# A change to a kernel

A Trainium2 kernel in raw Bass. Each change is traced through the code before it is run; then its result is given, and at the end why.

## The inputs

From the reference program:

~~~python
kernel_name = 'mk_gnn_preln_d2_gnn_r8_a18b32'
~~~

The reference program's inputs, by name, type and shape:

~~~text
x: float32 [6250, 64]
src: int32 [200000]
dst: int32 [200000]
edge_attr_16: float32 [200000, 16]
L0_gnn_msg_w: float32 [3, 144, 64]
L0_gnn_msg_b: float32 [3, 64]
L0_gnn_upd_w: float32 [3, 128, 64]
L0_gnn_upd_b: float32 [3, 64]
L1_gnn_W1: float32 [64, 128]
L1_gnn_b1: float32 [128]
L1_gnn_W2: float32 [128, 64]
L1_gnn_b2: float32 [64]
L1_gnn_t: float32 [1]
~~~

## The kernel

This version passes the check below. Parts that the changes do not touch are left out, as marked.

~~~python
from contextlib import ExitStack
import concourse.bass as bass
from concourse import mybir
P = 128
N = 6250
D = 64
ED = 16
E = 200000
LAYERS = 3
H1 = 128
NT = -(-N // P)
NP = NT * P
K = 4
UE = P * K
TURNS = -(-E // (2 * UE * 4))
# ... lines 16 to 22 stand in the diff
NG = len(GROUPS)
START_ROWS = EP + NP
# ... lines 25 to 31 left out
I32 = mybir.dt.int32
# ... lines 33 to 35 left out
AX = mybir.AxisListType
# ... lines 37 to 41 left out
def build(nc, x, src, dst, dst_before, dst_last, attr, msg_w, msg_b, upd_w, upd_b, w1, b1, w2, b2, t, out):
    with ExitStack() as ctx:
        def sb(name, shape, dt=F32):
            return ctx.enter_context(nc.sbuf_tensor(name, shape, dt))
        def ps(name):
            return [ctx.enter_context(nc.psum_tensor(f"{name}{i}", [P, 512], F32)) for i in range(2)]
        def sem(name):
            return ctx.enter_context(nc.semaphore(name))
        table = nc.dram_tensor("table", (NP, D), F32).ap()
# ... lines 51 to 60 stand in the diff
        ab = big[:, :].rearrange("p (c f) -> p c f", c=NT)
        res = sb("res", [P, NT, D])
        G = sb("G", [P, 4, K, 2, D])
        V = sb("V", [P, 2, K, 2, D])
        At = sb("At", [2 * ED, 2, UE])
        So = sb("So", [P, 2, 2 * K * 2 * D])
        afill = sb("afill", [P, 2, UE])
        pre = sb("pre", [P, 2, UE])
# ... lines 69 to 79 stand in the diff
        b2_row = sb("b2_row", [1, D])
# ... lines 81 to 87 stand in the diff
        row_i = sb("row_i", [P, NT], I32)
        upto = sb("upto", [P, NT])
        before = sb("before", [P, NT])
        has = sb("has", [P, NT])
        cross = sb("cross", [P, NT])
# ... lines 93 to 106 stand in the diff
        zero_col = sb("zero_col", [1, 1])
        psN, psB, psV, psS = ps("psN"), ps("psB"), ps("psV"), ps("psS")
        HB = NT * D
        def run_max(r, a, b):
            return big[:, r * HB + a:r * HB + b]
        def logit(r):
            return big[:, r * HB + 520:r * HB + 520 + UE]
        def expo(r):
            return big[:, r * HB + 1040:r * HB + 1040 + 2 * UE]
        def weighted(r):
            return big[:, r * HB + 2064:r * HB + 2064 + UE]
        psM = psB + psN
        def update_columns(g):
# ... lines 120 to 125 stand in the diff
            return (i, j - 1) if j > 0 else (i - 1, 3)
        x_loaded = sem("x_loaded")
        dst_loaded = sem("dst_loaded")
        last_loaded = sem("last_loaded")
        zero_ready = sem("zero_ready")
        cleared = sem("cleared")
        consts_ready = sem("consts_ready")
# ... lines 133 to 146 left out
        var_ready = sem("var_ready")
        std_ready = sem("std_ready")
        h_ready = sem("h_ready")
        table_weights_in = sem("table_weights_in")
        edge_weights_in = sem("edge_weights_in")
        upd_weights_in = sem("upd_weights_in")
        mlp_loaded = sem("mlp_loaded")
        tab_turned = sem("tab_turned")
        tab_copied = sem("tab_copied")
        tab_mult = sem("tab_mult")
        ab_ready = sem("ab_ready")
# ... lines 158 to 162 left out
        pe_turn = sem("pe_turn")
# ... lines 164 to 179 left out
        seam_loaded = sem("seam_loaded")
        seam_spread = sem("seam_spread")
        masked = sem("masked")
        agg_ready = sem("agg_ready")
# ... lines 184 to 190 stand in the diff
        carry_ready = sem("carry_ready")
        max_ready = sem("max_ready")
        fall_ready = sem("fall_ready")
        ln_step = sem("ln_step")
        diff_ready = sem("diff_ready")
        exp_ready = sem("exp_ready")
# ... lines 197 to 205 stand in the diff
        fin_copied = sem("fin_copied")
        fin_hidden = sem("fin_hidden")
# ... lines 208 to 216 left out
        max_u = maxima.rearrange("f (u e) -> u f e", e=UE)
# ... lines 218 to 223 left out
        block = ctx.enter_context(nc.Block())
        @block.sync
# ... lines 226 to 232 stand in the diff
            sp.dma_start(b1_col[:, :], b1.rearrange("(p a) -> p a", a=1)).then_inc(mlp_loaded, 16)
            sp.dma_start(b2_row[:, :], b2.rearrange("(a n) -> a n", a=1)).then_inc(mlp_loaded, 16)
            sp.dma_start(t_col[:, :], t.partition_broadcast(P)).then_inc(mlp_loaded, 16)
# ... lines 236 to 238 left out
            for h in range(2):
                for q in range(4):
                    a, w = q * (HALF // 4), HALF // 4
                    sp.dma_start(keep[D * h:D * h + D, a:a + w],
                                 keep_d[h * HALF + a:h * HALF + a + w].partition_broadcast(D)).then_inc(keep_loaded, 16)
# ... lines 244 to 249 left out
            def load_idx(w, i, j):
# ... lines 251 to 270 stand in the diff
                    for j in range(4):
# ... lines 272 to 277 left out
                        for h in range(2):
# ... lines 279 to 285 stand in the diff
                round_edges(l)
            round_edges(LAYERS - 1)
            for g, (c0, n) in enumerate(GROUPS):
                sp.wait_ge(msg_ready, g + 1)
                sp.dma_start(table_v[:, c0:c0 + n, :], ab[:, c0:c0 + n, 0:D]).then_inc(table_stored, 16)
            with sp.Fori(0, TURNS) as i:
                for j in range(4):
                    load_idx((i + LAYERS * TURNS) * 4 + j, i, j)
            W = (LAYERS + 1) * UNITS
# ... lines 295 to 310 stand in the diff
            sp.wait_ge(out_stored, 16 * NG)
        @block.gpsimd
        def _(pool):
            pool.iota(node_i[:, :], pattern=[[1, NT]], base=0, channel_multiplier=NT).then_inc(ids_ready, 1)
            pool.memset(ident[:, :], 0.0).then_inc(ids_ready, 1)
            pool.wait_ge(ids_ready, 2)
            pool.affine_select(out=ident[:, :], in_=ident[:, :], compare_op=ALU.not_equal, fill=1.0, base=0,
                               pattern=[[-1, P]], channel_multiplier=1).then_inc(consts_ready, 1)
            pool.wait_ge(rows_found, 1)
            dst_rows = dst.rearrange("(a b) -> a b", b=ROW)
            for c in range(NT):
# ... lines 322 to 328 stand in the diff
            pool.wait_ge(index_ready, 2)
            pool.wait_ge(cleared, 16 * 2)
            for r in range(2):
                pool.wait_ge(max_stored[r], 16)
                pool.wait_ge(s_stored[r], 32)
            def fetch(w, j):
                pool.wait_ge(idx_ready[j], (w - j) * 4 + 16)
                pool.sem_inc(pool_turn, 1)
# ... lines 337 to 342 left out
            def round_edges(l):
# ... lines 344 to 363 left out
                for g, (c0, n) in enumerate(GROUPS):
                    for c in range(c0, c0 + n):
                        pool.indirect_dma_start(
                            out=nodes[:, c, D:2 * D], out_offset=None, in_=sums,
                            in_offset=bass.IndirectOffsetOnAxis(ap=end_i[:, c:c + 1], axis=0)).then_inc(agg_got[g], 16)
# ... lines 369 to 371 left out
            pool.wait_ge(table_stored, 16 * NG * (LAYERS + 1))
            with pool.Fori(0, TURNS) as i:
                for j in range(4):
                    fetch((i + LAYERS * TURNS) * 4 + j, j)
            W = (LAYERS + 1) * UNITS
# ... lines 377 to 383 stand in the diff
                        out=ab[:, c, :], out_offset=None, in_=numden,
                        in_offset=bass.IndirectOffsetOnAxis(ap=end_i[:, c:c + 1], axis=0)).then_inc(agg_got[g], 16)
# ... lines 386 to 391 stand in the diff
                act.dma_start(clear_v[:, 8 * q:8 * q + 8, :], zeros.broadcast_to([P, 8, ZW])).then_inc(s, 16)
            for s in (m_ready, so_ready, logit_ready, pen_ready, exp_ready):
                act.sem_inc(s, CREDIT)
            act.wait_ge(var_ready, 1)
            nc.scalar.activation(std[:, :], var[:, :], ACT.Sqrt).then_inc(std_ready, 1)
            def columns(turned, copied, bank, tile, base, g, used=None):
                n = GROUPS[g][1]
                rows = D if tile is table_columns else P
                act.wait_ge(turned, base + g + 1)
                if g >= 2:
                    act.wait_ge(used, base + g - 1)
                nc.scalar.activation(tile(g)[0:rows, 0:n * P], bank[g % 2][0:rows, 0:n * P], ACT.Copy).then_inc(copied, 1)
# ... lines 404 to 410 stand in the diff
                        w, r = (l * TURNS + i) * 4 + j, j % 2
                        act.wait_ge(pre_ready, done(w))
                        act.wait_ge(s_ready, freed(w, 2))
                        nc.scalar.activation(m[:, r, :], pre[:, r, :], ACT.Relu).then_inc(m_ready, 1)
# ... lines 415 to 417 left out
                        nc.scalar.activation(rows, psS[r][:, :].rearrange("p (k h f) -> p k h f", k=K, h=2),
                                             ACT.Copy).then_inc(so_ready, 1)
# ... lines 420 to 439 stand in the diff
                v, r = i * 4 + j, j % 2
                act.wait_ge(b_ready, done(v + LAYERS * UNITS))
                act.wait_ge(diff_ready, freed(v, 2))
                nc.scalar.activation(logit(r), psM[j][:, :], ACT.Copy, scale=t_col[:, 0:1]).then_inc(logit_ready, 1)
                nc.scalar.activation(pre[:, r, :], keep[:, bass.ds(v * UE, UE)], ACT.Copy,
                                     scale=FAR, bias=-FAR).then_inc(pen_ready, 1)
            def middle(i, j):
                v, r = i * 4 + j, j % 2
# ... lines 448 to 454 stand in the diff
                act.wait_ge(s_turned, done(w))
                store_slot(w, j)
                rows = So[:, r, :].rearrange("p (h k q f) -> p q k h f", h=2, k=K, q=2)
                for q, bank in ((0, psS[r]), (1, psV[r])):
                    ins = nc.scalar.activation(rows[:, q], bank[:, :].rearrange("p (k h f) -> p k h f", k=K, h=2), ACT.Copy)
                ins.then_inc(so_ready, 1)
# ... lines 461 to 470 left out
            front(0, 0)
            turn(0, first=True)
            with act.Fori(1, TURNS - 1) as i:
                turn(i)
# ... lines 475 to 481 stand in the diff
                if g >= 2:
                    act.wait_ge(fin_mult, g - 1)
                nc.scalar.activation(m[:, g % 2, 0:n * P], psB[g % 2][:, 0:n * P], ACT.Relu, bias=b1_col[:, 0:1])\
                    .then_inc(fin_relu, 1)
        @block.tensor
        def _(pe):
            for s in (v_turned, b_ready, s_turned):
                pe.sem_inc(s, CREDIT)
            pe.wait_ge(consts_ready, 1)
            def turn_nodes(turned, copied, bank, base, g):
                c0, n = GROUPS[g]
                if g >= 2:
                    pe.wait_ge(copied, base + g - 1)
# ... lines 495 to 524 stand in the diff
                pe.wait_ge(edge_weights_in, l * 32 + 32)
                pe.wait_ge(ab_ready, l * NG + NG)
                pe.sem_inc(pe_turn, 1)
                with pe.Fori(0, TURNS) as i:
                    for j in range(4):
# ... lines 530 to 532 left out
                        for k in range(K):
                            ins = pe.transpose(by_k(psV[r][:, :], k), V[:, r, k].rearrange("p h f -> p (h f)"), ident[:, :])
# ... lines 535 to 539 left out
                        for k in range(K):
                            ins = pe.matmul(by_k(psB[r][:, :], k), G[:, j, k].rearrange("p h f -> p (h f)"), ident[:, :],
                                            start=False, stop=(k == K - 1))
                        ins.then_inc(b_ready, 1)
                        pe.wait_ge(s_ready, done(w))
                        pe.wait_ge(so_ready, freed(w, 2))
                        for k in range(K):
                            ins = pe.transpose(psS[r][:, k * P:(k + 1) * P], by_k(sT[:, r, :], k), ident[:, :])
# ... lines 548 to 554 stand in the diff
                    if s == 1:
# ... lines 556 to 576 stand in the diff
                pe.wait_ge(weighted_ready, freed(v, 4))
                pe.wait_ge(logit_ready, freed(v, 4))
                for k in range(K):
                    ins = pe.transpose(by_k(psM[j][:, :], k), G[:, j, k].rearrange("p h f -> p (h f)"), ident[:, :])
                ins.then_inc(b_ready, 1)
            def back(i, j):
# ... lines 583 to 585 left out
                for tile, bank in ((sT, psS[r]), (afill, psV[r])):
                    for k in range(K):
                        ins = pe.transpose(bank[:, k * P:(k + 1) * P], by_k(tile[:, r, :], k), ident[:, :])
# ... lines 589 to 598 stand in the diff
            pe.wait_ge(mlp_loaded, 80)
            for g, (c0, n) in enumerate(GROUPS):
                if g == 0:
                    pe.wait_ge(agg_ready, LAYERS * NG + 1)
                    turn_nodes(fin_turned, fin_copied, psN, 0, 0)
                if g + 1 < NG:
                    pe.wait_ge(agg_ready, LAYERS * NG + g + 2)
# ... lines 606 to 614 left out
                for c in range(n):
                    o = psV[g % 2][:, c * D:(c + 1) * D]
                    pe.matmul(o, m[:, g % 2, c * P:(c + 1) * P], w2_sb[:, :], start=True, stop=False)
                    ins = pe.matmul(o, ones[0:1, :], b2_row[0:1, :], start=False, stop=True)
                ins.then_inc(fin_mult, 1)
        @block.vector
        def _(dve):
            steps = [0]
            def step(ins):
                steps[0] += 1
                ins.then_inc(v_step, 1)
# ... lines 626 to 633 stand in the diff
                dve.sem_inc(s, CREDIT)
            dve.wait_ge(dst_loaded, 32)
            nc.vector.tensor_tensor(big[:, 4096:4096 + KEEP_W // 4].bitcast(U8), big[:, 0:KEEP_W].bitcast(I32),
                                    big[:, 2048:2048 + KEEP_W].bitcast(I32), ALU.is_equal).then_inc(keep_ready, 1)
            dve.wait_ge(ids_ready, 2)
            step(nc.vector.tensor_copy(node_f[:, :], node_i[:, :]))
# ... lines 640 to 646 stand in the diff
            nc.vector.tensor_copy(row_i[:, :], row_f[:, :]).then_inc(rows_found, 1)
            def layer_norm(last):
                def wide(a):
                    return a[:, :].unsqueeze(2).broadcast_to([P, NT, D])
                lo, hi = nodes[:, :, 0:D], nodes[:, :, D:2 * D]
# ... lines 652 to 654 left out
                step(nc.vector.tensor_tensor(hi, lo, lo, ALU.mult))
                step(nc.vector.tensor_reduce(var[:, :], hi, AX.X, ALU.add))
                nc.vector.tensor_scalar(var[:, :], var[:, :], 1.0 / D, EPS_LN, ALU.mult, ALU.add).then_inc(var_ready, 1)
                dve.wait_ge(std_ready, last)
# ... lines 659 to 674 stand in the diff
                                           op0=ALU.mult, op1=ALU.add).then_inc(upto_ready, 1)
            dve.wait_ge(bounds_loaded, 16)
            dve.wait_ge(upto_ready, 1)
            tt, ts = nc.vector.tensor_tensor, nc.vector.tensor_scalar
# ... lines 679 to 686 left out
            step(ts(mean[:, :], before[:, :], float(HALF), None, ALU.is_lt))
            step(ts(tmp[:, :], upto[:, :], float(HALF), None, ALU.is_gt))
            step(tt(cross[:, :], mean[:, :], tmp[:, :], ALU.mult))
            step(nc.vector.scalar_tensor_tensor(out=tmp[:, :], in0=before[:, :], scalar=-float(HALF), in1=cross[:, :],
# ... lines 691 to 696 stand in the diff
            nc.vector.tensor_copy(seam_i[:, :], seam_all[:, :]).then_inc(index_ready, 1)
            def tiles(a, c0, n):
                return a[:, c0:c0 + n].unsqueeze(2).broadcast_to([P, n, D])
# ... lines 700 to 707 stand in the diff
                dve.wait_ge(keep_loaded, 128)
                dve.wait_ge(reset, l * 2 + 2)
                dve.sem_inc(dve_turn, 1)
                with dve.Fori(0, TURNS) as i:
                    for j in range(4):
# ... lines 713 to 715 left out
                        nc.vector.tensor_tensor_scan(afill[:, r, :], kept, psV[r][:, :], afill[:, 1 - r, UE - 1:UE],
                                                     ALU.mult, ALU.add).then_inc(filled, 1)
                        dve.wait_ge(filled, done(w))
                        dve.wait_ge(b_ready, done(w))
                        nc.vector.tensor_tensor(pre[:, r, :], afill[:, r, :], psB[r][:, :], ALU.add).then_inc(pre_ready, 1)
                        dve.wait_ge(m_ready, done(w))
                        dve.wait_ge(s_turned, freed(w, 2))
                        nc.vector.tensor_tensor_scan(sT[:, r, :], kept, m[:, r, :], sT[:, 1 - r, UE - 1:UE],
                                                     ALU.mult, ALU.add).then_inc(s_ready, 1)
# ... lines 725 to 731 stand in the diff
                agg = nodes[:, c0:c0 + n, D:2 * D]
                dve.wait_ge(agg_got[g], l * (16 * n) + 16 * n)
# ... lines 734 to 762 stand in the diff
                step(tt(hi, lo, lo, ALU.mult))
                step(nc.vector.tensor_reduce(vg, hi, AX.X, ALU.add))
                ts(vg, vg, 1.0 / D, EPS_LN, ALU.mult, ALU.add).then_inc(var_ready, 1)
            def norm_end(g):
                c0, n = GROUPS[g]
                lo = nodes[:, c0:c0 + n, 0:D]
                dve.wait_ge(std_ready, g + 2)
                step(nc.vector.reciprocal(std[:, c0:c0 + n], std[:, c0:c0 + n]))
                step(tt(lo, lo, tiles(std, c0, n), ALU.mult))
# ... lines 772 to 785 stand in the diff
            step(nc.vector.memset(afill[:, 1, UE - 1:UE], 0.0))
            def front(i, j):
                v, r = i * 4 + j, j % 2
                dve.wait_ge(max_stored[r], i * 32 + 16 * (j // 2) + 16)
                nc.vector.tensor_copy(run_max(r, 0, 1), run_max(1 - r, UE, UE + 1)).then_inc(carry_ready, 1)
                dve.wait_ge(carry_ready, done(v))
                dve.wait_ge(logit_ready, done(v))
                dve.wait_ge(pen_ready, done(v))
                nc.vector.tensor_tensor_scan(run_max(r, 1, UE + 1), pre[:, r, :], logit(r), run_max(r, 0, 1),
                                             ALU.add, ALU.max).then_inc(max_ready, 1)
                dve.wait_ge(max_ready, done(v))
                tt(expo(r)[:, 0:UE], run_max(r, 0, UE), run_max(r, 1, UE + 1), ALU.subtract).then_inc(fall_ready, 1)
                tt(expo(r)[:, UE:2 * UE], logit(r), run_max(r, 1, UE + 1), ALU.subtract)
                dve.wait_ge(fall_ready, done(v))
                tt(expo(r)[:, 0:UE], expo(r)[:, 0:UE], pre[:, r, :], ALU.add).then_inc(diff_ready, 1)
            def back(i, j):
# ... lines 802 to 809 left out
                nc.vector.tensor_tensor_scan(sT[:, r, :], expo(r)[:, 0:UE], weighted(r),
                                             sT[:, 1 - r, UE - 1:UE], ALU.mult, ALU.add).then_inc(s_ready, 1)
                dve.wait_ge(den_ready, done(v))
                dve.wait_ge(s_ready, done(w))
            def turn(i, last=False):
                for j in range(4):
                    if not (last and j == 3):
                        front(*after(i, j))
                    back(i, j)
            front(0, 0)
# ... lines 820 to 849 stand in the diff
                tt(nodes[:, c0:c0 + n, 0:D], nodes[:, c0:c0 + n, 0:D], num, ALU.add).then_inc(agg_ready, 1)
                if g >= 2:
                    dve.wait_ge(fin_mult, g - 1)
                    tt(res[:, c0 - 8:c0 - 4, :], res[:, c0 - 8:c0 - 4, :],
                       psV[g % 2][:, 0:4 * D].rearrange("p (c f) -> p c f", c=4), ALU.add).then_inc(fin_done, 1)
# ... lines 855 to 887 left out
~~~

## The check

Each version is built for the chip and then run in the instruction-level simulator with its race detector on. The run must end, and the outputs must be finite and agree with the reference within bounds. A version can fail by a data race, a semaphore race, a deadlock, NaN or inf, wrong values, a read of memory that it has not written, or a refusal by the build. The simulator fills memory that was never written with NaN and refuses most reads of bytes that still belong to an earlier tile.

## Change 1, to the kernel above

~~~diff
--- before.py
+++ after.py
@@ -16,7 +16,7 @@
 UNITS = 4 * TURNS
 HALF = UNITS * UE
 EP = 2 * HALF
-ROW = 512
+ROW = 256
 ROWS = EP // ROW
 KEEP_W = EP // P
 GROUPS = [(c, min(4, NT - c)) for c in range(0, NT, 4)]
@@ -51,10 +51,9 @@
         start_rows = nc.dram_tensor("start_rows", (START_ROWS, D), F32).ap()
         sums = nc.dram_tensor("sums", (EP, D), F32).ap()
         numden = nc.dram_tensor("numden", (EP, 2 * D), F32).ap()
-        maxima = nc.dram_tensor("maxima", (D, HALF), F32).ap()
+        maxima = nc.dram_tensor("maxima", (2 * D, HALF), F32).ap()
         keep_d = nc.dram_tensor("keep_d", (EP,), U8).ap()
         bounds_d = nc.dram_tensor("bounds_d", (NP + 1,), F32).ap()
-        seam_max_d = nc.dram_tensor("seam_max_d", (2, D), F32).ap()
         keep = sb("keep", [P, HALF], U8)
         nodes = sb("nodes", [P, NT, 2 * D])
         big = sb("big", [P, NT * 2 * D])
@@ -69,11 +68,11 @@
         m = sb("m", [P, 2, UE])
         sT = sb("sT", [P, 2, UE])
         idx = sb("idx", [P, 4, 2 * K], I32)
-        wij = sb("wij", [D, 2 * D])
+        wtab = sb("wtab", [D, 3 * D])
         wc = sb("wc", [2 * ED, 2 * D])
         wu = sb("wu", [2 * D, D])
-        mb_row = sb("mb_row", [1, 2 * D])
-        ub_row = sb("ub_row", [1, D])
+        mb_all = sb("mb_all", [P, 2 * D])
+        ub_col = sb("ub_col", [D, 1])
         w1_sb = sb("w1_sb", [D, H1])
         w2_sb = sb("w2_sb", [H1, D])
         b1_col = sb("b1_col", [H1, 1])
@@ -81,7 +80,8 @@
         t_col = sb("t_col", [P, 1])
         ident = sb("ident", [P, P])
         ones = sb("ones", [1, P])
-        ones_w = pre[:, 1, 0:ROWS]
+        def row_wide(tile):
+            return tile[:, :, :].rearrange("p r e -> p (r e)")[:, 0:ROWS]
         node_i = sb("node_i", [P, NT], I32)
         node_f = sb("node_f", [P, NT])
         row_f = sb("row_f", [P, NT])
@@ -93,14 +93,13 @@
         tmp = sb("tmp", [P, NT])
         start_i = sb("start_i", [P, NT], I32)
         end_i = sb("end_i", [P, NT], I32)
-        seam_part = sb("seam_part", [P, 2])
-        seam_all = sb("seam_all", [P, 2])
-        seam_i = sb("seam_i", [P, 2], I32)
+        seam_part = sb("seam_part", [P, 3])
+        seam_all = sb("seam_all", [P, 3])
+        seam_i = sb("seam_i", [P, 3], I32)
         seam_row = sb("seam_row", [P, D])
-        seam_sum = sb("seam_sum", [P, 2 * D])
-        seam_max = G[:, 1].rearrange("p k h f -> p (k h) f")[:, 0:2, :]
-        seam_col = sb("seam_col", [D, 1])
-        seam_f = G[:, 0].rearrange("p k h f -> p (k h) f")[:, 0:3, :]
+        seam_sum = sb("seam_sum", [P, D])
+        seam_part0, seam_part1, seam_max, seam_f = (
+            G[0:1, j].rearrange("p k h f -> p (k h) f")[:, 0:2, :] for j in range(4))
         mean = sb("mean", [P, NT])
         var = sb("var", [P, NT])
         std = sb("std", [P, NT])
@@ -120,6 +119,8 @@
             return V[:, g % 2].rearrange("p k h f -> p (k h f)")
         def table_columns(g):
             return afill[:, g % 2, :]
+        def table_bank(g, c):
+            return (psS, psV)[c // 2][g % 2]
         def after(i, j):
             return (i, j + 1) if j < 3 else (i + 1, 0)
         def ahead(i, j):
@@ -184,7 +185,8 @@
         upd_turned = sem("upd_turned")
         upd_copied = sem("upd_copied")
         upd_mult = sem("upd_mult")
-        upd_done = sem("upd_done")
+        x_kept = sem("x_kept")
+        identity_copied = sem("identity_copied")
         msg_ready = sem("msg_ready")
         logit_ready = sem("logit_ready")
         pen_ready = sem("pen_ready")
@@ -197,9 +199,10 @@
         weighted_ready = sem("weighted_ready")
         den_ready = sem("den_ready")
         max_stored = [sem(f"max_stored{j}") for j in range(2)]
-        seam_col_got = sem("seam_col_got")
-        seam_cols_stored = sem("seam_cols_stored")
-        seam_max_loaded = sem("seam_max_loaded")
+        seam_parts_in = sem("seam_parts_in")
+        seam_joined = sem("seam_joined")
+        seam_patched = sem("seam_patched")
+        res_ready = sem("res_ready")
         seam_diff = sem("seam_diff")
         seam_exp = sem("seam_exp")
         fin_turned = sem("fin_turned")
@@ -226,7 +229,7 @@
         def _(sp):
             sp.dma_start(big[:, 0:KEEP_W].bitcast(I32), dst.rearrange("(p e) -> p e", p=P)).then_inc(dst_loaded, 16)
             sp.dma_start(big[:, 2048:2048 + KEEP_W].bitcast(I32), dst_before.rearrange("(p e) -> p e", p=P)).then_inc(dst_loaded, 16)
-            sp.dma_start(pre[:, 0, 0:ROWS].bitcast(I32), dst_last.partition_broadcast(P)).then_inc(last_loaded, 16)
+            sp.dma_start(row_wide(pre).bitcast(I32), dst_last.partition_broadcast(P)).then_inc(last_loaded, 16)
             sp.dma_start(res[:, :, :], x_v).then_inc(x_loaded, 16)
             sp.dma_start(w1_sb[:, :], w1).then_inc(mlp_loaded, 16)
             sp.dma_start(w2_sb[:, :], w2).then_inc(mlp_loaded, 16)
@@ -251,20 +254,20 @@
                 sp.wait_ge(b_ready, freed(w, 4))
                 sp.dma_start(idx[:, j, :], src_u[i * 4 + j]).then_inc(idx_ready[j], 16)
             def table_weights(l):
-                sp.dma_start(wij[:, 0:D], msg_w[l, 0:D, :]).then_inc(table_weights_in, 16)
-                sp.dma_start(wij[:, D:2 * D], msg_w[l, D:2 * D, :]).then_inc(table_weights_in, 16)
-                sp.dma_start(mb_row[:, 0:D], msg_b[bass.ds(l, 1), :]).then_inc(table_weights_in, 16)
+                sp.dma_start(wtab[:, 0:D], msg_w[l, 0:D, :]).then_inc(table_weights_in, 16)
+                sp.dma_start(wtab[:, D:2 * D], msg_w[l, D:2 * D, :]).then_inc(table_weights_in, 16)
+                sp.dma_start(mb_all[:, 0:D], msg_b[bass.ds(l, 1), :].broadcast_to([P, D])).then_inc(table_weights_in, 16)
             def round_edges(l):
                 sp.wait_ge(tab_mult, l * NG + NG)
                 sp.dma_start(wc[0:ED, 0:D], msg_w[l, 2 * D:2 * D + ED, :]).then_inc(edge_weights_in, 16)
                 sp.dma_start(wc[ED:2 * ED, D:2 * D], msg_w[l, 2 * D:2 * D + ED, :]).then_inc(edge_weights_in, 16)
                 sp.dma_start(wu[:, :], upd_w[l, :, :]).then_inc(upd_weights_in, 16)
-                sp.dma_start(ub_row[:, :], upd_b[bass.ds(l, 1), :]).then_inc(upd_weights_in, 16)
-                if not isinstance(l, int):
-                    table_weights(l + 1)
+                sp.dma_start(ub_col[:, :], upd_b[bass.ds(l, 1), :].rearrange("a f -> f a")).then_inc(upd_weights_in, 16)
                 for g, (c0, n) in enumerate(GROUPS):
                     sp.wait_ge(ab_ready, l * NG + g + 1)
                     sp.dma_start(table_v[:, c0:c0 + n, :], ab[:, c0:c0 + n, D:2 * D]).then_inc(table_stored, 16)
+                if not isinstance(l, int):
+                    table_weights(l + 1)
                 sp.wait_ge(seam_got, l * 16 + 16)
                 sp.dma_start(start_rows[HALF:HALF + 1, :], seam_row[0:1, :]).then_inc(seam_stored, 16)
                 with sp.Fori(0, TURNS) as i:
@@ -279,7 +282,7 @@
                             sp.dma_start(V[:, j % 2, :, h, :], start_u[h, i * 4 + j]).then_inc(v_ready[j % 2], 16)
                 for r in range(2):
                     sp.wait_ge(s_stored[r], l * (64 * TURNS) + (64 * TURNS + 32))
-                sp.dma_start(seam_sum[:, 0:D], sums[HALF - 1, :].partition_broadcast(P)).then_inc(seam_loaded, 16)
+                sp.dma_start(seam_sum[:, :], sums[HALF - 1, :].partition_broadcast(P)).then_inc(seam_loaded, 16)
             sp.wait_ge(v_step, WEIGHTS_CLEAR)
             table_weights(0)
             with sp.Fori(0, LAYERS - 1) as l:
@@ -295,16 +298,16 @@
             for r in range(2):
                 sp.wait_ge(s_stored[r], 32 * (1 + W // 2))
                 sp.wait_ge(max_stored[r], 16 * (1 + UNITS // 2))
-            sp.dma_start(seam_sum[:, :], numden[HALF - 1, :].partition_broadcast(P)).then_inc(seam_loaded, 16)
             column = sp.value_load(seam_i[0:1, 1:2], min_val=0, max_val=HALF - 1)
-            sp.dma_start(seam_col[:, :], maxima[:, bass.ds(column, 1)],
-                         allow_slow_non_contiguous=True).then_inc(seam_col_got, 16)
-            sp.dma_start(seam_max_d[0, :].rearrange("(f a) -> f a", a=1),
-                         run_max(1, UE, UE + 1)[0:D, :]).then_inc(seam_cols_stored, 16)
-            sp.wait_ge(seam_col_got, 16)
-            sp.dma_start(seam_max_d[1, :].rearrange("(f a) -> f a", a=1), seam_col[:, :]).then_inc(seam_cols_stored, 16)
-            sp.wait_ge(seam_cols_stored, 32)
-            sp.dma_start(seam_max[:, :, :], seam_max_d.partition_broadcast(P)).then_inc(seam_max_loaded, 16)
+            last_row = numden[HALF:EP, :][bass.ds(column, 1), :].rearrange("a (q f) -> a q f", q=2)
+            sp.dma_start(seam_part0, numden[HALF - 1:HALF, :].rearrange("a (q f) -> a q f", q=2)).then_inc(seam_parts_in, 16)
+            sp.dma_start(seam_part1, last_row).then_inc(seam_parts_in, 16)
+            sp.dma_start(seam_max[:, 0, :], maxima[0:D, HALF - 1:HALF].rearrange("f a -> a f"),
+                         allow_slow_non_contiguous=True).then_inc(seam_parts_in, 16)
+            sp.dma_start(seam_max[:, 1, :], maxima[D:2 * D, bass.ds(column, 1)].rearrange("f a -> a f"),
+                         allow_slow_non_contiguous=True).then_inc(seam_parts_in, 16)
+            sp.wait_ge(seam_joined, 1)
+            sp.dma_start(last_row, seam_part1).then_inc(seam_patched, 16)
             for g, (c, n) in enumerate(GROUPS):
                 sp.wait_ge(fin_done, g + 1)
                 sp.dma_start(out_v[:, c:c + n, :], res[:, c:c + n, :]).then_inc(out_stored, 16)
@@ -322,7 +325,7 @@
                 if c >= 4:
                     pool.wait_ge(row_counted, c - 3)
                 pool.indirect_dma_start(
-                    out=G[:, c % 4].rearrange("p k h f -> p (k h f)").bitcast(I32), out_offset=None, in_=dst_rows,
+                    out=G[:, c % 4].rearrange("p k h f -> p (k h f)")[:, 0:ROW].bitcast(I32), out_offset=None, in_=dst_rows,
                     in_offset=bass.IndirectOffsetOnAxis(ap=row_i[:, c:c + 1], axis=0)).then_inc(row_got[c % 4], 16)
             pool.wait_ge(seam_parts, 1)
             pool.partition_all_reduce(seam_all[:, :], seam_part[:, :], P, bass.bass_isa.ReduceOp.add).then_inc(seam_reduced, 1)
@@ -377,7 +380,7 @@
             for r in range(2):
                 pool.wait_ge(s_stored[r], 32 * (1 + W // 2))
                 pool.wait_ge(max_stored[r], 16 * (1 + UNITS // 2))
-            pool.wait_ge(seam_cols_stored, 32)
+            pool.wait_ge(seam_patched, 16)
             for g, (c0, n) in enumerate(GROUPS):
                 for c in range(c0, c0 + n):
                     pool.indirect_dma_start(
@@ -386,6 +389,9 @@
         @block.scalar
         def _(act):
             act.wait_ge(zero_ready, 1)
+            act.wait_ge(last_loaded, 16)
+            act.wait_ge(dst_loaded, 32)
+            act.wait_ge(x_loaded, 16)
             zeros = So[:, :, :].rearrange("p r f -> p (r f)")[:, 0:ZW].unsqueeze(1)
             for q in range(8):
                 s = s_stored[q % 2] if q < 4 else max_stored[q % 2] if q < 6 else cleared
@@ -404,7 +410,7 @@
             def store_slot(w, j):
                 act.wait_ge(s_stored[j % 2], (w - j) * 16 + 32 * (j // 2) + 32)
             for g in range(NG):
-                columns(tab_turned, tab_copied, psV, table_columns, 0, g, tab_mult)
+                columns(tab_turned, tab_copied, psN, table_columns, 0, g, tab_mult)
             def round_edges(l):
                 with act.Fori(0, TURNS) as i:
                     for j in range(4):
@@ -420,20 +426,40 @@
                         act.wait_ge(so_ready, done(w))
                         for h in range(2):
                             act.dma_start(sums_u[h, i * 4 + j], So[:, r, h * K * D:(h + 1) * K * D]).then_inc(s_stored[r], 16)
+            def update_and_table(l, g):
+                n = GROUPS[g][1]
+                act.wait_ge(upd_mult, l * NG + g + 1)
+                if g >= 2:
+                    act.wait_ge(tab_mult, l * NG + (NG + g - 1))
+                nc.scalar.activation(table_columns(g)[0:D, 0:n * P], psB[g % 2][0:D, 0:n * P], ACT.Relu,
+                                     bias=ub_col[:, 0:1]).then_inc(tab_copied, 1)
+            def keep_rows(l, g):
+                c0, n = GROUPS[g]
+                act.wait_ge(tab_mult, l * NG + (NG + g + 1))
+                for a in range(0, n, 2):
+                    b = min(2, n - a)
+                    ins = nc.scalar.activation(
+                        nodes[:, c0 + a:c0 + a + b, 0:D],
+                        table_bank(g, a)[:, 0:3 * D * b].rearrange("p (c f) -> p c f", c=b)[:, :, 2 * D:3 * D], ACT.Copy)
+                ins.then_inc(x_kept, 1)
             with act.Fori(0, LAYERS - 1) as l:
                 round_edges(l)
                 for s in range(NG + 2):
                     if s < NG:
                         columns(upd_turned, upd_copied, psN, update_columns, l * NG, s, upd_mult)
+                    if 1 <= s < NG + 1:
+                        update_and_table(l, s - 1)
                     if s >= 2:
-                        columns(tab_turned, tab_copied, psV, table_columns, l * NG + NG, s - 2, tab_mult)
+                        keep_rows(l, s - 2)
             round_edges(LAYERS - 1)
-            for s in range(NG + 1):
+            for s in range(NG + 2):
                 if s < NG:
                     columns(upd_turned, upd_copied, psN, update_columns, (LAYERS - 1) * NG, s, upd_mult)
-                if s >= 1:
-                    c0, n = GROUPS[s - 1]
-                    act.wait_ge(var_ready, s + 1)
+                if 1 <= s < NG + 1:
+                    update_and_table(LAYERS - 1, s - 1)
+                if s >= 2:
+                    c0, n = GROUPS[s - 2]
+                    act.wait_ge(var_ready, s)
                     nc.scalar.activation(std[:, c0:c0 + n], var[:, c0:c0 + n], ACT.Sqrt).then_inc(std_ready, 1)
             act.wait_ge(mlp_loaded, 80)
             def front(i, j):
@@ -448,7 +474,7 @@
                 act.wait_ge(diff_ready, done(v))
                 nc.scalar.activation(expo(r), expo(r), ACT.Exp).then_inc(exp_ready, 1)
                 act.wait_ge(max_ready, done(v))
-                act.dma_start(max_u[v], run_max(r, 1, UE + 1)[D:2 * D, :]).then_inc(max_stored[r], 16)
+                act.dma_start(max_u[v], run_max(r, 1, UE + 1)).then_inc(max_stored[r], 16)
             def back(i, j):
                 v, r = i * 4 + j, j % 2
                 w = v + LAYERS * UNITS
@@ -475,7 +501,7 @@
             turn(TURNS - 1, last=True)
             back(TURNS - 1, 3)
             act.wait_ge(seam_diff, 1)
-            nc.scalar.activation(seam_f[:, 0:2, :], seam_max[:, :, :], ACT.Exp).then_inc(seam_exp, 1)
+            nc.scalar.activation(seam_f, seam_max, ACT.Exp).then_inc(seam_exp, 1)
             for g, (c0, n) in enumerate(GROUPS):
                 columns(fin_turned, fin_copied, psN, update_columns, 0, g, fin_hidden)
                 act.wait_ge(fin_hidden, g + 1)
@@ -495,30 +521,37 @@
                 for c in range(n):
                     ins = pe.transpose(bank[g % 2][:, c * P:(c + 1) * P], nodes[:, c0 + c, :], ident[:, :])
                 ins.then_inc(turned, 1)
-            def make_table(base, g):
+            def make_table(base, g, last=False):
                 pe.wait_ge(tab_copied, base + g + 1)
+                if last:
+                    if g >= 2:
+                        pe.wait_ge(res_ready, g - 1)
+                elif g >= 2:
+                    pe.wait_ge(ab_ready, base + g - 1)
+                    if not isinstance(base, int):
+                        pe.wait_ge(x_kept, base + (g - 1 - NG))
+                for c in range(GROUPS[g][1]):
+                    x_t = table_columns(g)[0:D, c * P:(c + 1) * P]
+                    if last:
+                        ins = pe.matmul(psS[g % 2][:, c * D:(c + 1) * D], x_t, ident[0:D, 0:D], start=True, stop=True)
+                    else:
+                        ins = pe.matmul(table_bank(g, c)[:, c % 2 * 3 * D:(c % 2 + 1) * 3 * D], x_t, wtab[:, :],
+                                        start=True, stop=True)
+                ins.then_inc(tab_mult, 1)
+            def update(l, g):
+                n = GROUPS[g][1]
+                pe.wait_ge(upd_copied, l * NG + g + 1)
                 if g >= 2:
-                    pe.wait_ge(ab_ready, base + g - 1)
-                for c in range(GROUPS[g][1]):
-                    o = psS[g % 2][:, c * P:(c + 1) * P]
-                    pe.matmul(o, table_columns(g)[0:D, c * P:(c + 1) * P], wij[:, :], start=True, stop=False)
-                    ins = pe.matmul(o, ones[0:1, :], mb_row[0:1, :], start=False, stop=True)
-                ins.then_inc(tab_mult, 1)
-            def update(base, g):
-                pe.wait_ge(upd_copied, base + g + 1)
-                if g >= 2:
-                    pe.wait_ge(upd_done, base + g - 1)
-                for c in range(GROUPS[g][1]):
-                    o = psB[g % 2][:, c * D:(c + 1) * D]
-                    pe.matmul(o, update_columns(g)[:, c * P:(c + 1) * P], wu[:, :], start=True, stop=False)
-                    ins = pe.matmul(o, ones[0:1, :], ub_row[0:1, :], start=False, stop=True)
-                ins.then_inc(upd_mult, 1)
+                    pe.wait_ge(tab_copied, l * NG + (NG + g - 1))
+                pe.matmul(psB[g % 2][0:D, 0:n * P], wu[:, :], update_columns(g)[:, 0:n * P], start=True, stop=True)\
+                    .then_inc(upd_mult, 1)
             pe.wait_ge(h_ready, 1)
             pe.wait_ge(v_step, WEIGHTS_CLEAR)
             pe.wait_ge(table_weights_in, 48)
+            pe.wait_ge(identity_copied, 1)
             for s in range(NG + 1):
                 if s < NG:
-                    turn_nodes(tab_turned, tab_copied, psV, 0, s)
+                    turn_nodes(tab_turned, tab_copied, psN, 0, s)
                 if s >= 1:
                     make_table(0, s - 1)
             def round_edges(l):
@@ -548,7 +581,7 @@
                         ins.then_inc(s_turned, 1)
             with pe.Fori(0, LAYERS - 1) as l:
                 round_edges(l)
-                for s in range(NG + 3):
+                for s in range(NG + 2):
                     if s < NG:
                         pe.wait_ge(agg_ready, l * NG + s + 1)
                         turn_nodes(upd_turned, upd_copied, psN, l * NG, s)
@@ -556,21 +589,22 @@
                         pe.wait_ge(upd_weights_in, l * 32 + 32)
                         pe.wait_ge(table_weights_in, l * 48 + 96)
                     if 1 <= s < NG + 1:
-                        update(l * NG, s - 1)
-                    if 2 <= s < NG + 2:
-                        pe.wait_ge(upd_done, l * NG + s - 1)
-                        turn_nodes(tab_turned, tab_copied, psV, l * NG + NG, s - 2)
-                    if s >= 3:
-                        make_table(l * NG + NG, s - 3)
+                        update(l, s - 1)
+                    if s >= 2:
+                        make_table(l * NG + NG, s - 2)
+                pe.wait_ge(x_kept, l * NG + NG)
+                pe.sem_inc(pe_turn, 1)
             round_edges(LAYERS - 1)
             pe.wait_ge(upd_weights_in, LAYERS * 32)
-            for s in range(NG + 1):
+            for s in range(NG + 2):
                 if s < NG:
                     pe.wait_ge(agg_ready, (LAYERS - 1) * NG + s + 1)
                     turn_nodes(upd_turned, upd_copied, psN, (LAYERS - 1) * NG, s)
-                if s >= 1:
-                    update((LAYERS - 1) * NG, s - 1)
-            pe.wait_ge(upd_done, LAYERS * NG)
+                if 1 <= s < NG + 1:
+                    update(LAYERS - 1, s - 1)
+                if s >= 2:
+                    make_table(LAYERS * NG, s - 2, last=True)
+            pe.wait_ge(res_ready, NG)
             def front(i, j):
                 v = i * 4 + j
                 pe.wait_ge(gathered[j], i * 128 + (LAYERS * TURNS * 128 + 128))
@@ -589,10 +623,11 @@
                 ins.then_inc(s_turned, 1)
             def turn(i, last=False):
                 for j in range(4):
-                    if not (last and j == 3):
-                        front(*after(i, j))
+                    if not (last and j >= 2):
+                        front(*after(*after(i, j)))
                     back(i, j)
             front(0, 0)
+            front(0, 1)
             with pe.Fori(0, TURNS - 1) as i:
                 turn(i)
             turn(TURNS - 1, last=True)
@@ -626,8 +661,8 @@
                 dve.wait_ge(v_step, steps[0])
             step(nc.vector.memset(zero_col[:, :], 0.0))
             step(nc.vector.memset(ones[:, :], 1.0))
-            step(nc.vector.memset(ones_w, 1.0))
-            step(nc.vector.memset(mb_row[:, :], 0.0))
+            step(nc.vector.memset(sT[:, :, :], 1.0))
+            step(nc.vector.memset(mb_all[:, :], 0.0))
             step(nc.vector.memset(wc[:, :], 0.0))
             nc.vector.memset(So[:, :, :], 0.0).then_inc(zero_ready, 1)
             for s in (filled, pre_ready, s_ready, carry_ready, max_ready, fall_ready, diff_ready, weighted_ready, den_ready):
@@ -640,7 +675,7 @@
             dve.wait_ge(last_loaded, 16)
             for c in range(NT):
                 ins = nc.vector.scalar_tensor_tensor(
-                    out=m[:, 0, 0:ROWS], in0=pre[:, 0, 0:ROWS].bitcast(I32), scalar=node_f[:, c:c + 1], in1=ones_w,
+                    out=row_wide(m), in0=row_wide(pre).bitcast(I32), scalar=node_f[:, c:c + 1], in1=row_wide(sT),
                     op0=ALU.is_le, op1=ALU.mult, accum_out=row_f[:, c:c + 1])
                 step(ins)
             step(nc.vector.tensor_scalar(row_f[:, :], row_f[:, :], float(ROWS - 1), None, ALU.min))
@@ -659,16 +694,17 @@
                 step(nc.vector.reciprocal(std[:, :], std[:, :]))
                 step(nc.vector.tensor_tensor(lo, lo, wide(std), ALU.mult))
                 return nc.vector.tensor_scalar(lo, lo, 0.0, None, ALU.max)
+            dve.wait_ge(consts_ready, 1)
+            nc.vector.tensor_copy(wtab[:, 2 * D:3 * D], ident[0:D, 0:D]).then_inc(identity_copied, 1)
             dve.wait_ge(x_loaded, 16)
             layer_norm(1).then_inc(h_ready, 1)
-            step(nc.vector.memset(sT[:, 0, :], 1.0))
             for c in range(NT):
                 dve.wait_ge(row_got[c % 4], 16 * (c // 4 + 1))
                 if c >= 2:
                     dve.wait_ge(row_counted, c - 1)
                 nc.vector.scalar_tensor_tensor(
-                    out=m[:, c % 2, :], in0=G[:, c % 4].rearrange("p k h f -> p (k h f)").bitcast(I32),
-                    scalar=node_f[:, c:c + 1], in1=sT[:, 0, :],
+                    out=m[:, c % 2, 0:ROW], in0=G[:, c % 4].rearrange("p k h f -> p (k h f)")[:, 0:ROW].bitcast(I32),
+                    scalar=node_f[:, c:c + 1], in1=sT[:, 0, 0:ROW],
                     op0=ALU.is_le, op1=ALU.mult, accum_out=upto[:, c:c + 1]).then_inc(row_counted, 1)
             dve.wait_ge(row_counted, NT)
             nc.vector.scalar_tensor_tensor(out=upto[:, :], in0=row_f[:, :], scalar=float(ROW), in1=upto[:, :],
@@ -691,6 +727,7 @@
                                                 op0=ALU.add, op1=ALU.mult, accum_out=seam_part[:, 0:1]))
             step(nc.vector.scalar_tensor_tensor(out=tmp[:, :], in0=upto[:, :], scalar=-float(HALF + 1), in1=cross[:, :],
                                                 op0=ALU.add, op1=ALU.mult, accum_out=seam_part[:, 1:2]))
+            step(nc.vector.tensor_reduce(seam_part[:, 2:3], cross[:, :], AX.X, ALU.add))
             dve.sem_inc(seam_parts, 1)
             dve.wait_ge(seam_reduced, 1)
             step(ts(seam_all[:, 0:1], seam_all[:, 0:1], float(HALF), None, ALU.add))
@@ -700,8 +737,12 @@
             def copy_table(base, g):
                 c0, n = GROUPS[g]
                 dve.wait_ge(tab_mult, base + g + 1)
-                nc.vector.tensor_copy(ab[:, c0:c0 + n, :], psS[g % 2][:, 0:n * P].rearrange("p (c f) -> p c f", c=n))\
-                    .then_inc(ab_ready, 1)
+                for a in range(0, n, 2):
+                    b = min(2, n - a)
+                    ins = tt(ab[:, c0 + a:c0 + a + b, :],
+                             table_bank(g, a)[:, 0:3 * D * b].rearrange("p (c f) -> p c f", c=b)[:, :, 0:2 * D],
+                             mb_all[:, :].unsqueeze(1).broadcast_to([P, b, 2 * D]), ALU.add)
+                ins.then_inc(ab_ready, 1)
             def round_edges(l):
                 nc.vector.memset(afill[:, 1, UE - 1:UE], 0.0).then_inc(reset, 1)
                 nc.vector.memset(sT[:, 1, UE - 1:UE], 0.0).then_inc(reset, 1)
@@ -725,7 +766,7 @@
                         dve.wait_ge(s_ready, done(w))
                 dve.wait_ge(seam_loaded, l * 16 + 16)
                 nc.vector.tensor_tensor(ab[:, :, 0:D], tiles(cross, 0, NT),
-                                        seam_sum[:, 0:D].unsqueeze(1).broadcast_to([P, NT, D]), ALU.mult).then_inc(seam_spread, 1)
+                                        seam_sum[:, :].unsqueeze(1).broadcast_to([P, NT, D]), ALU.mult).then_inc(seam_spread, 1)
                 dve.wait_ge(seam_spread, l + 1)
             def take_sums(l, g):
                 c0, n = GROUPS[g]
@@ -734,29 +775,24 @@
                 tt(agg, agg, tiles(has, c0, n), ALU.mult).then_inc(masked, 1)
                 dve.wait_ge(masked, l * NG + g + 1)
                 tt(agg, agg, ab[:, c0:c0 + n, 0:D], ALU.add).then_inc(agg_ready, 1)
-            def relu_update(l, g):
-                c0, n = GROUPS[g]
-                dve.wait_ge(upd_mult, l * NG + g + 1)
-                ts(nodes[:, c0:c0 + n, 0:D], psB[g % 2][:, 0:n * D].rearrange("p (c f) -> p c f", c=n), 0.0, None,
-                   ALU.max).then_inc(upd_done, 1)
             for g in range(NG):
                 copy_table(0, g)
             with dve.Fori(0, LAYERS - 1) as l:
                 round_edges(l)
-                for s in range(NG + 3):
-                    if s < NG:
-                        take_sums(l, s)
-                    if 1 <= s < NG + 1:
-                        relu_update(l, s - 1)
-                    if s >= 3:
-                        copy_table(l * NG + NG, s - 3)
+                take_sums(l, 0)
+                for s in range(NG + 2):
+                    if s + 1 < NG:
+                        take_sums(l, s + 1)
+                    if s >= 2:
+                        copy_table(l * NG + NG, s - 2)
             round_edges(LAYERS - 1)
             def norm_start(g):
                 c0, n = GROUPS[g]
                 rg, lo, hi = res[:, c0:c0 + n, :], nodes[:, c0:c0 + n, 0:D], nodes[:, c0:c0 + n, D:2 * D]
                 mg, vg = mean[:, c0:c0 + n], var[:, c0:c0 + n]
-                dve.wait_ge(upd_done, (LAYERS - 1) * NG + g + 1)
-                step(tt(rg, rg, lo, ALU.add))
+                dve.wait_ge(tab_mult, LAYERS * NG + g + 1)
+                tt(rg, rg, psS[g % 2][:, 0:n * D].rearrange("p (c f) -> p c f", c=n), ALU.add).then_inc(res_ready, 1)
+                dve.wait_ge(res_ready, g + 1)
                 step(nc.vector.tensor_reduce(mg, rg, AX.X, ALU.add))
                 step(ts(mg, mg, 1.0 / D, None, ALU.mult))
                 step(tt(lo, rg, tiles(mean, c0, n), ALU.subtract))
@@ -772,14 +808,14 @@
                 ts(ab[:, c0:c0 + n, 0:D], lo, 0.0, EPS_MSG, ALU.max, ALU.add).then_inc(msg_ready, 1)
                 dve.wait_ge(msg_ready, g + 1)
                 step(ts(lo, lo, 0.0, None, ALU.max))
-            for s in range(NG + 2):
-                if s < NG:
-                    take_sums(LAYERS - 1, s)
-                if 1 <= s < NG + 1:
-                    relu_update(LAYERS - 1, s - 1)
-                    norm_start(s - 1)
-                if s >= 2:
-                    norm_end(s - 2)
+            take_sums(LAYERS - 1, 0)
+            for s in range(NG + 3):
+                if s + 1 < NG:
+                    take_sums(LAYERS - 1, s + 1)
+                if 2 <= s < NG + 2:
+                    norm_start(s - 2)
+                if s >= 3:
+                    norm_end(s - 3)
             dve.wait_ge(table_stored, 16 * NG * (LAYERS + 1))
             step(nc.vector.memset(run_max(1, UE, UE + 1), -FAR))
             step(nc.vector.memset(sT[:, 1, UE - 1:UE], 0.0))
@@ -820,30 +856,21 @@
             with dve.Fori(0, TURNS - 1) as i:
                 turn(i)
             turn(TURNS - 1, last=True)
-            dve.wait_ge(seam_max_loaded, 16)
-            step(tt(seam_f[:, 2, :], seam_max[:, 0, :], seam_max[:, 1, :], ALU.max))
-            tt(seam_max[:, :, :], seam_max[:, :, :], seam_f[:, 2, :].unsqueeze(1).broadcast_to([P, 2, D]),
-               ALU.subtract).then_inc(seam_diff, 1)
+            dve.wait_ge(seam_parts_in, 64)
+            flag = seam_all[0:1, 2:3]
+            top = pre[0:1, 0, 0:D].unsqueeze(1)
+            step(tt(top, seam_max[:, 0:1, :], seam_max[:, 1:2, :], ALU.max))
+            tt(seam_max, seam_max, top.broadcast_to([1, 2, D]), ALU.subtract).then_inc(seam_diff, 1)
             dve.wait_ge(seam_exp, 1)
-            dve.wait_ge(seam_loaded, 16 * (LAYERS + 1))
-            step(tt(seam_sum[:, :].rearrange("p (q f) -> p q f", q=2), seam_sum[:, :].rearrange("p (q f) -> p q f", q=2),
-                    seam_f[:, 0, :].unsqueeze(1).broadcast_to([P, 2, D]), ALU.mult))
-            step(ts(seam_f[:, 1, :], seam_f[:, 1, :], -1.0, None, ALU.add))
-            def rows_of(a, n):
-                return a.unsqueeze(1).broadcast_to([P, n, D])
-            work = sT[:, :, :].rearrange("p r e -> p (r e)")
+            step(ts(seam_f[:, 1, :], seam_f[:, 1, :], -1.0, flag, ALU.add, ALU.mult))
+            step(ts(seam_f[:, 1, :], seam_f[:, 1, :], 1.0, None, ALU.add))
+            step(ts(seam_f[:, 0, :], seam_f[:, 0, :], flag, None, ALU.mult))
+            step(tt(seam_part0, seam_part0, seam_f[:, 0:1, :].broadcast_to([1, 2, D]), ALU.mult))
+            step(tt(seam_part1, seam_part1, seam_f[:, 1:2, :].broadcast_to([1, 2, D]), ALU.mult))
+            tt(seam_part1, seam_part1, seam_part0, ALU.add).then_inc(seam_joined, 1)
             for g, (c0, n) in enumerate(GROUPS):
                 dve.wait_ge(agg_got[g], LAYERS * 16 * n + 16 * n)
-                both = ab[:, c0:c0 + n, :].rearrange("p c (q f) -> p c q f", q=2)
                 num, den = ab[:, c0:c0 + n, 0:D], ab[:, c0:c0 + n, D:2 * D]
-                f1 = work[:, 0:n * D].rearrange("p (c f) -> p c f", c=n)
-                add = work[:, 512:512 + n * 2 * D].rearrange("p (c q f) -> p c q f", c=n, q=2)
-                tt(add, cross[:, c0:c0 + n].unsqueeze(2).unsqueeze(3).broadcast_to([P, n, 2, D]),
-                   seam_sum[:, :].rearrange("p (q f) -> p q f", q=2).unsqueeze(1).broadcast_to([P, n, 2, D]), ALU.mult)
-                step(tt(f1, tiles(cross, c0, n), rows_of(seam_f[:, 1, :], n), ALU.mult))
-                step(ts(f1, f1, 1.0, None, ALU.add))
-                step(tt(both, both, f1.unsqueeze(2).broadcast_to([P, n, 2, D]), ALU.mult))
-                step(tt(both, both, add, ALU.add))
                 step(nc.vector.reciprocal(den, den))
                 step(tt(num, num, den, ALU.mult))
                 step(tt(num, num, tiles(has, c0, n), ALU.mult))
~~~

### Trace

1. The hunks, in order.
   - ROW becomes 256.
   - `maxima` doubles and `seam_max_d` goes.
   - `wij` becomes `wtab` [64,192], `mb_row` becomes `mb_all` [128,128], and `ub_row` becomes `ub_col` [64,1].
   - `row_wide` views span both slots of `pre`, `m` and `sT`.
   - `seam_part0`, `seam_part1`, `seam_max` and `seam_f` are one-partition views of G.
   - `table_bank` spreads the table over psS and psV.
   - `upd_done` goes. New semaphores are `x_kept`, `identity_copied`, `res_ready`, `seam_parts_in`, `seam_joined` and `seam_patched`.
   - SP loads weights later and patches one `numden` row.
   - ACT waits for loads before clearing, applies the update's relu with bias, and copies x back into `nodes`.
   - PE produces the update transposed, and runs `front` two units ahead.
   - DVE adds the bias in `copy_table`, reads psS in `norm_start`, and joins the seam on one row.

2. Constants: TURNS = 49, UNITS = 196, HALF = 100352, EP = 200704, ROWS = 784, NT = 49. NG is 13, twelve groups of 4 and one of 1. `row_wide` takes 784 of 1024 elements. The row gather fills 256 of 512 elements of `G[:, c % 4]`, and the DVE reads the same 256. The ones come from `step(nc.vector.memset(sT[:, :, :], 1.0))`, and no printed line rewrites sT before the row counts. Five steps precede `zero_ready`, as before, so WEIGHTS_CLEAR still covers `mb_all` and `wc`. The host line that forms `dst_last` is left out.

3. Does the identity part of `wtab` exist before use? DVE waits `consts_ready`, copies, and increments `identity_copied`. PE waits for it ahead of the first table. The SP loads touch columns 0:128 only. The upper half of `mb_all` stays zero from the memset, and the DMA fills 0:D. SBUF growth is negative: wtab adds 256 bytes, while seam_sum and ub_col give back about 508.

4. Can `table_weights(l + 1)` overwrite `mb_all` under DVE? SP now first passes every `sp.wait_ge(ab_ready, l * NG + g + 1)`, so the bias adds of all 13 groups are complete. `wtab` is free by the earlier wait `tab_mult` at l*13+13. PE waits `l * 48 + 96` at s == 1, and `make_table` starts at s = 2. `ub_col` of layer l arrives after `tab_mult` l*13+13; each of those followed a `tab_copied`, hence the ACT read of the old bias.

5. Update operands: stationary `wu` [128,64], moving columns [128,n*128], output psB [64,512 at most], one bank. Relu with the per-partition `ub_col` matches the transposed layout. `make_table` uses [64,128] by [64,192]; two tiles occupy columns 0:192 and 192:384. Each is a lone start/stop matmul, so clearing the bank's bits loses no partial sum.

6. Counts in layer l. For g = 2, `update` waits tab_copied l*13+14, meaning group 0's psB read is over. `make_table` waits ab_ready l*13+14 and x_kept l*13+1, so both readers of group 0's banks are over. For g = 12 these are l*13+24 and l*13+11, group 10 in each case. `update_and_table` waits tab_mult l*13+12+g before reusing its afill slot. For groups 0 and 1, the edge loop's readers precede agg_ready, turning and upd_mult.

7. Is there a circular wait? PE step s runs turn(s), update(s-1), table(s-2). ACT step s runs columns(s), relu(s-1), keep(s-2). DVE has already done `take_sums` for s. PE's table(s-2) needs relu(s-2) from ACT step s-1 and keep(s-4) from step s-2. Each wait points to an earlier position. At s = 14 only table(12), keep(12) and copy(12) remain.

8. Does the next layer read `nodes` after ACT rewrites it? PE ends an iteration with `pe.wait_ge(x_kept, l * NG + NG)`, before the next round's transposes and before psS and psV are reused. Pool and DVE write the other half, D:2D. Rewriting group g waits for its own table, hence for its earlier transpose.

9. Suspicion: DVE's `copy_table` reads columns 0:128 of a table bank and ACT's `keep_rows` reads 128:192, both after the same tab_mult and with no order between them. Both are reads, so no data hazard exists. The Trainium skill's PSUM page says two engines reading one bank and quadrant together can collide on silicon and return wrong data. Whether the simulator's detector marks read against read is not settled by printed code. This remains an open risk; PE's later writes wait for both readers by step 6.

10. Last layer: tab_copied and tab_mult for group g reach 39+g+1, matching `LAYERS * NG + g + 1`. The table writes psS columns of 64; DVE adds them to `res` and increments `res_ready`. PE reuses the bank after g-1. ACT's Sqrt for g = s-2 waits var_ready s, and norm_start(g) produces g+2 = s. `norm_end` waits g+2 on std_ready, which ACT supplies one DVE step earlier. PE waits res_ready 13 before the final pass, so psS and, through the chain, psB are free.

11. PE lookahead: `front(0,0)`, `front(0,1)`, then front(v+2) ahead of back(v). psM has four banks. Front(v+2) waits weighted and logit of v-2, whose inputs need fronts no later than v-1 and old backs, all issued earlier on PE. The last turn issues no front for j = 2 or 3, giving 2 + 48*4 + 2 = 196 units. The omitted lines of ACT's `turn` body and of DVE's `back` are not guessed at.

12. Seam. SP waits for all s_stored and max_stored, so G's transposes are complete before four DMAs write its row 0. `max_u[v]` now stores 128 partitions, half 1 in D:2D, which matches `(h f)`. Four increments make 64, and DVE waits for all. `last_row` is HALF + (upto - HALF - 1) = upto - 1, the crossing node's end row. With flag 1, the result is part1*f1 + part0*f0, the old formula. With flag 0, f1 becomes 1 and f0 becomes 0. Flag is the all-reduced count in column 2, written by `tensor_reduce` beforehand. `top` uses pre, whose last ACT write DVE has waited for by pen_ready.

13. Does the pool gather the patched row? SP patches after `seam_joined`, and Pool waits `seam_patched` 16 before its `numden` gathers into `ab`. That also keeps `ab` clear of the late users of `big`. ACT's new initial waits are on DMAs that SP issues first with no printed wait, so start-up cannot lock.

14. Weighing: no lost wait, wrong count or illegal operand was found. The riskiest new access is the shared table bank. Its overwrite is closed by `pe.wait_ge(ab_ready, base + g - 1)` with the wait on `x_kept`; the two unordered reads carry the remaining doubt as a bank conflict. The forecast is a pass.

Verdict before the run: it passes the check (chance of passing: 66 in 100).

### Result

The version failed with a data race.

~~~text
PsumBankConflict: PSUM bank conflict (core 0): Activation READ(psS0) and the earlier DVE READ(psS0) both use PSUM bank 6, partitions 0-31, and nothing orders them: the earlier instruction is DVE instruction #760 and engine Activation is only synchronized with DVE instructions through #757.
Prior Instruction I-4726 : DVE TensorTensor wait:S[tab_mult]>=R[DVE_tmp_4723] out=[dt.float32@big_set:[[6272, 128], [1, 256]]] in=[dt.float32@psS0_set:[[512, 128], [192, 2], [1, 128]], dt.float32@mb_all_set:[[128, 128], [0, 2], [1, 128]]] op=AluOpType.add 
Current Instruction I-2237 : ACT Activation wait:S[tab_mult]>=R[Activation_tmp_2234] out=[dt.float32@nodes_set:[[6272, 128], [128, 2], [1, 64]]] in=[dt.float32@psS0_set+128:[[512, 128], [192, 2], [1, 64]], 0, 1, 0] func=ActivationFunctionType.Copy 
~~~

## Trying a fix

Step 9 found this fault. DVE #760 is the add of `copy_table` reading `psS0` columns 0:128 of each 192; the Activation read at `psS0+128` is the copy of `keep_rows`. Both wait only on `tab_mult`. ACT must wait for DVE's `ab_ready`, which closes `psV` as well.

~~~diff
--- before.py
+++ after.py
@@ -437,4 +437,5 @@
                 c0, n = GROUPS[g]
                 act.wait_ge(tab_mult, l * NG + (NG + g + 1))
+                act.wait_ge(ab_ready, l * NG + (NG + g + 1))
                 for a in range(0, n, 2):
                     b = min(2, n - a)
~~~

`ab_ready` at l*13+13+g+1 comes with DVE's last add for group g, so both its bank reads precede both ACT copies. PE already waits for `x_kept` before it reuses the banks. The new wait closes no circle: DVE's copy(g) needs table(g) and `take_sums` up to g+3, none of which needs keep(g). What remains is a second fault behind the first, in the seam join, the lookahead or left-out lines. Chance of passing: 82 in 100.

The patched version passed the check.

The run confirms that the added `ab_ready` wait orders the two readers and closes no circular wait; the patched version was not run on a chip. The patch cures the fault. It gives up the overlap of ACT's copy with DVE's add on one group's banks, and whatever follows that copy in ACT's queue waits with it. Ordering the two the other way, with DVE waiting for ACT's copy, would also separate the reads, so the try's "must" names one of two possible orders. The `tab_mult` wait kept above the new line adds no order, since DVE raises `ab_ready` for a group after waiting for the same `tab_mult` count.

## Why change 1 failed

The rule comes from the message, and the PSUM page of the Trainium skill agrees: two engines on one bank and 32-partition quadrant at once collide, reads against reads included. In the earlier kernel, the printed `copy_table` was the only reader of the table in psS; ACT read psS only in the edge and final passes.

A chip is exposed too (not run): the skill page reports `PSUM_COLLISION`, status 1004 and mostly wrong data when such reads overlap.

The trace in hindsight. Step 9 found the exact pair and then misjudged it. It wrote "Both are reads, so no data hazard exists" and treated the checker's view of two reads as unsettled. The skill page it cited had measured ScalarE-read with VectorE-read on one bank and quadrant: an error on every execute when the two streams overlapped, even with disjoint columns. The check's list does not name a bank conflict, so step 9 was right that the printed text left the detector's view open; the skill page's measurement was the reason to forecast a failure.

Step 9's fallback to step 6 answers a different question, since `ab_ready` and `x_kept` there order PE's next write, not the two readers. Step 14 then ranked the doubt below a pass; the wait that its "no lost wait" overlooked is ACT's on DVE's read, and the patched version passes with that wait alone added.

Step 3's space sum leaves out 12 bytes added by the three seam tiles and 4 freed with `seam_col`; growth is still negative.

To carry over. When a change makes a second engine access a PSUM bank on the same 32-partition quadrant, even if both engines only read, look for an order between the two accesses: sharing the producer's semaphore value does not order two readers, and disjoint columns do not separate them.
